# A change to a kernel

A Trainium2 kernel in raw Bass. Each change is traced through the code before it is run; then its result is given, and at the end why.

## The inputs

From the reference program:

~~~python
kernel_name = 'mk_conv_preact_d2_conv_nchw256_r2_c597e8'
~~~

The reference program's inputs, by name, type and shape:

~~~text
x: float32 [4, 128, 112, 112]
L0_conv_ln_gamma: float32 [128]
L0_conv_ln_beta: float32 [128]
L0_conv_w_qkv: float32 [384, 128]
L0_conv_b_qkv: float32 [384]
L0_conv_w_out: float32 [128, 128]
L0_conv_b_out: float32 [128]
L1_conv_Wqkv: float32 [128, 384]
L1_conv_bqkv: float32 [384]
L1_conv_dw_w: float32 [128, 1, 3, 3]
L1_conv_dw_b: float32 [128]
L1_conv_Wproj: float32 [128, 128]
L1_conv_bproj: float32 [128]
L1_conv_bn1_g: float32 [128]
L1_conv_bn1_b: float32 [128]
L1_conv_bn1_m: float32 [128]
L1_conv_bn1_v: float32 [128]
L1_conv_alpha1: float32 [1]
L1_conv_Wfc1: float32 [128, 1024]
L1_conv_bfc1: float32 [1024]
L1_conv_Wfc2: float32 [1024, 128]
L1_conv_bfc2: float32 [128]
L1_conv_bn2_g: float32 [128]
L1_conv_bn2_b: float32 [128]
L1_conv_bn2_m: float32 [128]
L1_conv_bn2_v: float32 [128]
L1_conv_alpha2: float32 [1]
~~~

## The kernel

This version passes the check below. Parts that the changes do not touch are left out, as marked.

~~~python
from contextlib import ExitStack
import numpy as np
import concourse.bass as bass
from concourse import mybir
F32 = mybir.dt.float32
BF16 = mybir.dt.bfloat16
F32R = mybir.dt.float32r
ALU = mybir.AluOpType
ACT = mybir.ActivationFunctionType
AX = mybir.AxisListType
P = 128
NIMG, C, H, W = 4, 128, 112, 112
HW = H * W
WIN, NH, HD = 8, 8, 16
STRIP_ROWS = WIN
STRIPS = H // STRIP_ROWS
STRIP = STRIP_ROWS * W
GROUP_PAIRS = (4, 3)
GROUP_FIRST = (0, 4)
GROUPS = 2 * STRIPS
QUADS = 4
VCOLS = 2 * (HD + 1)
# ... lines 23 to 37 left out
KV_CHUNKS = ((0, 2), (2, 2), (4, 2), (6, 1))
TAPS = [(dy, dx) for dy in range(3) for dx in range(3)]
NTAP = len(TAPS)
GN_EPS, LN_EPS, BN_EPS = 1e-5, 1e-5, 1e-5
VEC = ["gamma", "beta", "bq", "bk", "bout", "dwb", "bproj", "g1", "b1", "m1", "v1", "a1", "bfc2",
       "g2", "b2", "m2", "v2", "a2", "mask_lo", "mask_hi", "bv", "blq"]
NVEC = len(VEC)
WMATS = ["wq", "wk", "wv", "wout", "lwq", "lwk", "lwv", "wproj"]
CMATS = ["ident", "gmat", "cmask", "bias_lk", "bias_lv"]
def build(nc, x_d, vec_d, fc1b_d, dw_d, wm_d, cm_d, w1_d, w2_d, sel_d, out_d):
    with ExitStack() as ctx:
        def sb(name, shape, dt=F32, stack=ctx):
            return stack.enter_context(nc.sbuf_tensor(name, shape, dt))
        def sem(name):
            return ctx.enter_context(nc.semaphore(name))
        ximg = sb("ximg", [P, HW])
        vec = sb("vec", [P, NVEC])
        fc1b = sb("fc1b", [P, NF])
        dw = sb("dw", [P, 9])
        wm = sb("wm", [P, len(WMATS), P])
        cm = sb("cm", [P, len(CMATS), P])
        w1s = [sb(f"w1_{n}", [P, CM], F32R) for n in ("hi", "lo")]
        w2 = sb("w2", [P, NF, P])
        w2s = [sb(f"w2_{n}", [P, NS, P], F32R) for n in ("hi", "lo")]
        lws = [sb(f"lw_{n}", [P, 4, P], F32R) for n in ("hi", "lo")]
        ctxs = [sb(f"ctx_{n}", [P, P], F32R) for n in ("hi", "lo")]
        oring = sb("oring", [P, RING, QW])
        ident16 = sb("ident16", [P, P], BF16)
        sel16 = sb("sel16", [32, 16, P], BF16)
        neghalf = sb("neghalf", [P, 4])
        par = sb("par", [P, 16])
        gstats = sb("gstats", [P, GROUPS, 6])
        mv = sb("mv", [P, 2])
        gmv = sb("gmv", [P, 2])
        gdev = sb("gdev", [P, 2])
        gcoef = sb("gcoef", [P, 4])
# ... lines 74 to 80 stand in the diff
            return vec[:, k:k + n]
        def wmat(name):
            return wm[:, WMATS.index(name), :]
        def cmat(name):
            return cm[:, CMATS.index(name), :]
        PAR = ["bq_s", "bk_lo", "bk_hi", "s1", "B1", "cb", "s2", "B2", "r1", "r2", "K1", "K2"]
        def par_(name):
            k = PAR.index(name)
            return par[:, k:k + 1]
        stack_b = ExitStack()
        xg = sb("xg", [P, 2, 512], F32, stack_b)
        lnst = sb("lnst", [P, 2, 4, 6], F32, stack_b)
        lnmv = sb("lnmv", [P, 2, 4, 2], F32, stack_b)
        lnve = sb("lnve", [P, 2, 4], F32, stack_b)
        lnrs = sb("lnrs", [P, 2, 4], F32, stack_b)
# ... lines 96 to 102 stand in the diff
        rden = sb("rden", [P, 2, 4, 8], F32, stack_b)
        oh = sb("oh", [P, 2, 512], F32, stack_b)
        ot = sb("ot", [P, 2, 512], F32, stack_b)
        ob = sb("ob", [P, 2, 512], F32, stack_b)
        stack_b.close()
        stack_c = ExitStack()
        tfull = sb("tfull", [P, 2, STRIP], F32, stack_c)
        tsth = sb("tsth", [P, 2, STRIP], F32R, stack_c)
        tstl = sb("tstl", [P, 2, STRIP], F32R, stack_c)
        kv = sb("kv", [P, 4, 2, 2, P], F32, stack_c)
        krel = sb("krel", [P, 4, 2, P], F32, stack_c)
        stack_c.close()
        stack_s = ExitStack()
        w1f = sb("w1f", [P, CM], F32, stack_s)
        sel_f = sb("sel_f", [32, 16 * P], F32, stack_s)
        stack_s.close()
        tf = sb("tf", [P, 2, BLOCK])
        tbh = sb("tbh", [P, 2, BLOCK], F32R)
        tbl = sb("tbl", [P, 2, BLOCK], F32R)
        qf = sb("qf", [P, BLOCK])
        qh = sb("qh", [P, 2, BLOCK], F32R)
        ql = sb("ql", [P, 2, BLOCK], F32R)
        dwh = sb("dwh", [P, BLOCK], F32R)
        dwl = sb("dwl", [P, BLOCK], F32R)
        ub = sb("ub", [P, 2, BLOCK])
        t1 = sb("t1", [P, 2, BLOCK])
        t1h = sb("t1h", [P, 2, BLOCK], F32R)
# ... lines 130 to 137 left out
        bank = [ctx.enter_context(nc.psum_tensor(f"bank{n}", [P, 512], F32)) for n in range(8)]
        consts_loaded = sem("consts_loaded")
        x_loaded = [sem(f"x_loaded{n}") for n in range(2)]
        ones_set = sem("ones_set")
        waits_passed = sem("waits_passed")
        consts_cast = sem("consts_cast")
        par_sq = sem("par_sq")
        par_chain = sem("par_chain")
        par_ready = sem("par_ready")
        cb_mm = sem("cb_mm")
        gst_ready = sem("gst_ready")
        gmv_ready = sem("gmv_ready")
        gmean_mm = sem("gmean_mm")
        gdev1 = sem("gdev1")
        gdev_ready = sem("gdev_ready")
        gvar_mm = sem("gvar_mm")
        gvar_ready = sem("gvar_ready")
        grs_ready = sem("grs_ready")
        gcoef_ready = sem("gcoef_ready")
        xg_ready = sem("xg_ready")
        xt_mm = sem("xt_mm")
        lnst_ready = sem("lnst_ready")
        lnmv_ready = sem("lnmv_ready")
        lnve_ready = sem("lnve_ready")
        lnrs_ready = sem("lnrs_ready")
        xc_ready = sem("xc_ready")
        xnt_mm = sem("xnt_mm")
        xn_ready = sem("xn_ready")
        q_mm = sem("q_mm")
        q_ready = sem("q_ready")
        k_mm = sem("k_mm")
# ... lines 169 to 175 stand in the diff
        mt_ready = sem("mt_ready")
        st_mm = sem("st_mm")
        prob_ready = sem("prob_ready")
        pv_mm = sem("pv_mm")
        rden_ready = sem("rden_ready")
        oh_ready = sem("oh_ready")
        ot_mm = sem("ot_mm")
        ot_ready = sem("ot_ready")
        out_mm = sem("out_mm")
        ob_ready = sem("ob_ready")
        x1_ready = sem("x1_ready")
        pad_ready = sem("pad_ready")
        tfull_ready = sem("tfull_ready")
        tsth_ready = sem("tsth_ready")
        tstl_ready = sem("tstl_ready")
        tf_ready = sem("tf_ready")
        tbh_ready = sem("tbh_ready")
        tbl_ready = sem("tbl_ready")
        lq_mm = sem("lq_mm")
        qh_ready = sem("qh_ready")
        ql_ready = sem("ql_ready")
        weights_hi = sem("weights_hi")
        weights_lo = sem("weights_lo")
        kv_mm = sem("kv_mm")
        kv_ready = sem("kv_ready")
# ... lines 201 to 224 left out
        def windows(s, gg):
            w0, n = 2 * GROUP_FIRST[gg], 2 * GROUP_PAIRS[gg]
            a = ximg[:, bass.ds(s * STRIP, STRIP)]
            return a.rearrange("p (r w c) -> p w r c", r=WIN, w=W // WIN)[:, w0:w0 + n]
        def by_window(t, gg):
            n = 2 * GROUP_PAIRS[gg]
            return t[:, 0:64 * n].rearrange("p (w r c) -> p w r c", r=WIN, c=WIN)
        def group_loop(eng, i, step, prologue, epilogue):
            prologue(i * GROUPS)
            def strip(s, g0):
                for gg in range(2):
                    def near(k, g=g0 + gg if g0 is not None else None):
                        return g is None or 0 <= g + k < GROUPS
                    step(i * GROUPS + s * 2 + gg, s, gg, near)
# ... lines 239 to 241 left out
            strip(STRIPS - 1, GROUPS - 2)
            epilogue(i * GROUPS)
# ... lines 244 to 246 left out
                    def near(k, b=b0 + u if b0 is not None else None):
                        return b is None or 0 <= b + k < BLOCKS
# ... lines 249 to 254 left out
        def ring_rows(u):
            return slice(1 + BLOCK_ROWS * u, 1 + BLOCK_ROWS * (u + 1))
# ... lines 257 to 263 left out
        def _(sp):
            for dst, src in ((vec, vec_d), (fc1b, fc1b_d), (dw, dw_d), (wm, wm_d), (cm, cm_d),
                             (w1f, w1_d), (w2, w2_d), (sel_f, sel_d)):
# ... lines 267 to 278 left out
                    s = h * 2 + sp_
                    for bb in range(2):
                        store(i, s * 2 + bb, bb, i * BLOCKS + s * 2 + bb)
                    sp.wait_ge(x_loaded[sp_], (i * (STRIPS // 2) + (STRIPS // 2) + h) * 16)
                    hold(sp)
                    if last:
                        for bb in range(2):
                            sp.wait_ge(y_stored[bb], (i + 1) * (16 * STRIPS))
                    sp.dma_start(ximg[:, bass.ds(s * STRIP, STRIP)],
                                 x_d[bass.ds(i + 1, 1), :, bass.ds(s * STRIP, STRIP)]
                                 .rearrange("a p n -> p (a n)")).then_inc(x_loaded[sp_], 16)
                with sp.Fori(0, STRIPS // 2 - 1) as h:
                    strip(h, 0, False)
                    strip(h, 1, False)
                strip(STRIPS // 2 - 1, 0, False)
                strip(STRIPS // 2 - 1, 1, True)
            with sp.Fori(0, STRIPS) as s:
                for bb in range(2):
                    store(NIMG - 1, s * 2 + bb, bb, (NIMG - 1) * BLOCKS + s * 2 + bb)
            for bb in range(2):
                sp.wait_ge(y_stored[bb], 16 * NIMG * STRIPS)
        @block.gpsimd
        def _(pool):
            g = nc.gpsimd
# ... lines 303 to 309 stand in the diff
            g.tensor_tensor(par_("r1"), par_("s1"), neghalf[:, 0:1], ALU.pow).then_inc(par_chain, 1)
            g.tensor_tensor(par_("r2"), par_("s2"), neghalf[:, 0:1], ALU.pow).then_inc(par_chain, 1)
            def gn_coef(n):
                pool.wait_ge(gvar_ready, n + 1)
                hold(pool)
                g.tensor_tensor(gcoef[:, 0:1], gdev[:, 1:2], neghalf[:, 0:1], ALU.pow).then_inc(grs_ready, 1)
                pool.wait_ge(grs_ready, n + 1)
                hold(pool)
                g.tensor_scalar(gcoef[:, 1:2], gmv[:, 0:1], -1.0, gcoef[:, 0:1], ALU.mult, ALU.mult)\
                    .then_inc(gcoef_ready, 1)
            def ln_rstd(G, gg):
                n = GROUP_PAIRS[gg]
                pool.wait_ge(lnmv_ready, G + 1)
                hold(pool)
                g.tensor_scalar_add(lnve[:, gg, 0:n], lnmv[:, gg, 0:n, 1], LN_EPS).then_inc(lnve_ready, 1)
                pool.wait_ge(lnve_ready, G + 1)
                g.tensor_tensor(lnrs[:, gg, 0:n], lnve[:, gg, 0:n], neghalf[:, 0:n], ALU.pow)\
                    .then_inc(lnrs_ready, 1)
            def prologue(G):
                ln_rstd(G, 0)
                ln_rstd(G + 1, 1)
            def residual(G, s, gg):
                pool.wait_ge(ob_ready, G + 1)
                hold(pool)
                xw = windows(s, gg)
                g.tensor_tensor(xw, xw, by_window(ob[:, gg, :], gg), ALU.add).then_inc(x1_ready, 1)
# ... lines 336 to 340 left out
            def epilogue(G0):
                for gg in range(2):
                    residual(G0 + GROUPS - 2 + gg, STRIPS - 1, gg)
# ... lines 344 to 362 left out
                        g.memset(oring[:, RING - 1, :], 0.0).then_inc(pad_ready, 1)
                    for k in range(NS):
                        pool.wait_ge(hh_ready, B * NS + k + 1)
                        g.tensor_tensor(hl[:, k, :], hf[:, k % 2, :], hh[:, k, :].bitcast(F32),
                                        ALU.subtract).then_inc(hl_ready, 1)
                    if near(1):
                        residual_d(B + 1, b + 1, (u + 1) % 2)
                residual_d(i * BLOCKS, 0, 0)
                block_loop(pool, i, step_d)
        @block.scalar
        def _(act):
            a = nc.scalar
            act.wait_ge(consts_loaded, 16 * NCONST)
            a.activation(w1s[0][:], w1f[:], ACT.Copy)
            for k, j in enumerate(SPLIT_J):
                a.activation(w2s[0][:, k, :], w2[:, j, :], ACT.Copy)
            a.activation(lws[0][:], wm[:, WMATS.index("lwq"):WMATS.index("lwq") + 4, :], ACT.Copy)\
                .then_inc(weights_hi, 1)
            act.wait_ge(par_ready, 1)
            def xn_evac(G, gg):
                n = P * GROUP_PAIRS[gg]
                act.wait_ge(xnt_mm, G + 1)
                a.activation(xn[:, gg, 0:n], bank[5][:, 0:n], ACT.Identity, bias=v("beta"),
                             scale=v("gamma")).then_inc(xn_ready, 1)
# ... lines 387 to 411 stand in the diff
                a.activation(ot[:, gg, 0:n], bank[4][:, 0:n], ACT.Identity, bias=v("bv")).then_inc(ot_ready, 1)
            def ob_evac(G, gg):
                n = P * GROUP_PAIRS[gg]
                act.wait_ge(out_mm, G + 1)
                a.activation(ob[:, gg, 0:n], bank[5][:, 0:n], ACT.Identity, bias=v("bout"))\
                    .then_inc(ob_ready, 1)
            def prologue(G):
                xn_evac(G, 0)
                qk_evac(G, 0)
# ... lines 421 to 426 stand in the diff
                    qk_evac(G + 1, 1 - gg)
# ... lines 428 to 436 stand in the diff
                ob_evac(G0 + GROUPS - 1, 1)
            with act.Fori(0, NIMG) as i:
                group_loop(act, i, step, prologue, epilogue)
                def high_strip(s, sp):
                    act.wait_ge(tfull_ready, i * STRIPS + s + 1)
                    a.activation(tsth[:, sp, :], tfull[:, sp, :], ACT.Copy).then_inc(tsth_ready, 1)
                def strip_c(s):
                    for cc, (_, n) in enumerate(KV_CHUNKS):
                        K = (i * STRIPS + s) * len(KV_CHUNKS) + cc
                        act.wait_ge(kv_ready, K + 1)
                        a.activation(krel[:, cc, 0:n, :], kv[:, cc, 0:n, 0, :], ACT.Relu)\
                            .then_inc(krel_ready, 1)
                high_strip(0, 0)
                with act.Fori(0, STRIPS // 2 - 1) as h:
                    high_strip(h * 2 + 1, 1)
                    strip_c(h * 2)
                    high_strip(h * 2 + 2, 0)
                    strip_c(h * 2 + 1)
                high_strip(STRIPS - 1, 1)
                strip_c(STRIPS - 2)
                strip_c(STRIPS - 1)
                def tb_high(B, bb):
                    act.wait_ge(tf_ready, B + 1)
                    a.activation(tbh[:, bb, :], tf[:, bb, :], ACT.Copy).then_inc(tbh_ready, 1)
                def q_high(B, bb, prev=True, n=4):
# ... lines 462 to 464 left out
                    a.activation(qf[:], bank[n][:, 0:BLOCK], ACT.Relu, bias=v("blq"))
                    a.activation(qh[:, bb, :], bank[n][:, 0:BLOCK], ACT.Relu, bias=v("blq"))\
                        .then_inc(qh_ready, 1)
                def o_read(B, u, prev=True, after=True, n=4):
                    act.wait_ge(o_mm, B + 1)
                    rows = bank[n][:, 0:BLOCK].rearrange("p (r c) -> p r c", c=W)
                    for ring, row in ring_copies(u, prev, after):
                        a.activation(oring[:, ring, 1:W + 1], rows[:, row, :], ACT.Copy)
                    a.activation(oring[:, ring_rows(u), 1:W + 1], rows, ACT.Copy).then_inc(o_ready, 1)
                def dw_high(B):
                    act.wait_ge(tap_ready, (B + 1) * NTAP)
                    a.activation(dwh[:], bank[5][:, 0:BLOCK], ACT.Copy).then_inc(dwh_ready, 1)
                def scaled_x(B, b, bb):
                    a.activation(ub[:, bb, :], ximg[:, bass.ds(b * BLOCK, BLOCK)], ACT.Identity,
                                 bias=gpar[:, 1:2], scale=gpar[:, 0:1]).then_inc(u_ready, 1)
                def t1_high(B, bb):
                    act.wait_ge(t1_ready, B + 1)
                    a.activation(t1h[:, bb, :], t1[:, bb, :], ACT.Copy).then_inc(t1h_ready, 1)
                    a.activation(wb[:, bb, :], t1[:, bb, :], ACT.Identity, bias=par_("K2"),
                                 scale=par_("s2")).then_inc(wb_ready, 1)
                def hidden(B, j):
                    H = B * NF + j
                    act.wait_ge(h_mm, H + 1)
                    if j not in SPLIT_J:
                        a.activation(hw[:, WHOLE_J.index(j), :], bank[j % FC1_BANKS][:, 0:BLOCK], ACT.Gelu,
                                     bias=fc1b[:, j:j + 1]).then_inc(hf_ready, 1)
# ... lines 491 to 494 left out
                    a.activation(hf[:, k % 2, :], bank[j % FC1_BANKS][:, 0:BLOCK], ACT.Gelu,
                                 bias=fc1b[:, j:j + 1]).then_inc(hf_ready, 1)
                    act.wait_ge(hf_ready, H + 1)
                    a.activation(hh[:, k, :], hf[:, k % 2, :], ACT.Copy).then_inc(hh_ready, 1)
# ... lines 499 to 505 left out
                            q_high(B + 4, u % 2)
                        if j == 2 and near(5):
                            tb_high(B + 5, (u + 1) % 2)
                        if j == 5 and near(1):
                            t1_high(B + 1, (u + 1) % 2)
                    if near(4):
                        o_read(B + 4, u, after=near(5))
                B0 = i * BLOCKS
                act.wait_ge(gpar_ready, i + 1)
                tb_high(B0, 0)
                tb_high(B0 + 1, 1)
                q_high(B0, 0, prev=False, n=0)
                tb_high(B0 + 2, 0)
                q_high(B0 + 1, 1, n=1)
                for k in range(2, 4):
                    o_read(B0 + k - 2, k - 2, prev=False, n=4 + k)
                    tb_high(B0 + k + 1, (k + 1) % 2)
                    q_high(B0 + k, k % 2, n=k)
                o_read(B0 + 2, 2, n=6)
                scaled_x(B0, 0, 0)
                dw_high(B0)
                o_read(B0 + 3, 3, n=7)
                t1_high(B0, 0)
                block_loop(act, i, step_d)
        @block.vector
        def _(dve):
            d = nc.vector
            dve.wait_ge(consts_loaded, 16 * NCONST)
            d.tensor_copy(ident16[:], cmat("ident"))
            d.tensor_copy(sel16[:].rearrange("p a b -> p (a b)"), sel_f[:]).then_inc(consts_cast, 1)
            d.tensor_scalar(par_("bq_s"), v("bq"), float(HD) ** -0.5, None, ALU.mult)
            d.tensor_tensor(par_("bk_lo"), v("bk"), v("mask_lo"), ALU.mult)
            d.tensor_tensor(par_("bk_hi"), v("bk"), v("mask_hi"), ALU.mult)
            d.tensor_scalar(par_("s1"), v("v1"), BN_EPS, None, ALU.add).then_inc(par_sq, 1)
            d.tensor_scalar(par_("s2"), v("v2"), BN_EPS, None, ALU.add).then_inc(par_sq, 1)
            dve.wait_ge(ones_set, 5)
            for s in range(2):
                c = (HD + 1) * s + HD
                for b in range(2):
                    d.memset(vx[64 * s:64 * s + 64, b, :, :, c:c + 1], 1.0)
            dve.wait_ge(par_chain, 2)
            d.tensor_tensor(par_("r1"), par_("r1"), v("g1"), ALU.mult)
            d.tensor_tensor(par_("r2"), par_("r2"), v("g2"), ALU.mult).then_inc(par_chain, 1)
            dve.wait_ge(par_chain, 3)
            d.tensor_tensor(par_("B1"), v("m1"), par_("r1"), ALU.mult)
            d.tensor_tensor(par_("B2"), v("m2"), par_("r2"), ALU.mult)
            d.tensor_tensor(par_("s1"), par_("r1"), v("a1"), ALU.add)
            d.tensor_tensor(par_("s2"), par_("r2"), v("a2"), ALU.add).then_inc(par_chain, 1)
            dve.wait_ge(par_chain, 4)
            d.tensor_tensor(par_("B1"), v("b1"), par_("B1"), ALU.subtract)
            d.tensor_tensor(par_("B2"), v("b2"), par_("B2"), ALU.subtract)
            dve.wait_ge(cb_mm, 1)
            d.tensor_tensor(par_("cb"), bank[7][:, 0:1], v("bproj"), ALU.add).then_inc(par_chain, 1)
            dve.wait_ge(par_chain, 5)
            d.scalar_tensor_tensor(par_("K1"), par_("cb"), par_("s1"), par_("B1"), ALU.mult, ALU.add)
            d.scalar_tensor_tensor(par_("K2"), v("bfc2"), par_("s2"), par_("B2"), ALU.mult, ALU.add)\
                .then_inc(par_ready, 1)
            dve.wait_ge(weights_hi, 1)
            d.tensor_tensor(w1s[1][:], w1f[:], w1s[0][:].bitcast(F32), ALU.subtract)
            for k, j in enumerate(SPLIT_J):
                d.tensor_tensor(w2s[1][:, k, :], w2[:, j, :], w2s[0][:, k, :].bitcast(F32), ALU.subtract)
            d.tensor_tensor(lws[1][:], wm[:, WMATS.index("lwq"):WMATS.index("lwq") + 4, :],
                            lws[0][:].bitcast(F32), ALU.subtract).then_inc(weights_lo, 1)
            dve.wait_ge(par_ready, 1)
# ... lines 570 to 585 left out
            def ln_stats(G, gg):
                n = GROUP_PAIRS[gg]
                dve.wait_ge(xt_mm, G + 1)
                for t in range(n):
                    m = d.bn_stats(lnst[:, gg, t, :], bank[5][:, P * t:P * t + P])
                m.then_inc(lnst_ready, 1)
                dve.wait_ge(lnst_ready, G + 1)
                hold(dve)
                for t in range(n):
                    m = d.bn_aggr(lnmv[:, gg, t, :], lnst[:, gg, t, :])
                m.then_inc(lnmv_ready, 1)
            def ln_norm(G, gg):
                n = GROUP_PAIRS[gg]
                dve.wait_ge(lnrs_ready, G + 1)
                for t in range(n):
                    m = d.tensor_scalar(xc[:, gg, P * t:P * t + P], bank[5][:, P * t:P * t + P],
                                        lnmv[:, gg, t, 0:1], lnrs[:, gg, t:t + 1], ALU.subtract, ALU.mult)
                m.then_inc(xc_ready, 1)
            def v_evac(G, gg):
                n = GROUP_PAIRS[gg]
                dve.wait_ge(v_mm, G + 1)
                for w2 in range(2):
                    for s in range(2):
                        src = bank[4][64 * w2:64 * w2 + 64, 0:P * n]\
                            .rearrange("p (t j s d) -> p t j s d", j=QUADS, s=2, d=HD)[:, :, :, s, :]
# ... lines 611 to 622 stand in the diff
                    m = d.tensor_reduce(mx[:, gg, 8 * b:8 * b + 8],
                                        bank[b][:].rearrange("p (e k) -> p e k", k=64), AX.X, ALU.max)
                m.then_inc(max_ready, 1)
            def mt_evac(G, gg):
                dve.wait_ge(mt_mm, G + 1)
                d.tensor_copy(mt16[:, gg, :], bank[4][0:32, 0:64].bitcast(BF16)).then_inc(mt_ready, 1)
            def normalise(G, gg, h):
                k = min(2, GROUP_PAIRS[gg] - 2 * h)
                dve.wait_ge(pv_mm, G * 2 + 1 + h)
                src = bank[6 + h][:, 0:k * QUADS * VCOLS].rearrange("p (t e c) -> p t e c", e=8, c=HD + 1)
                d.reciprocal(rden[:, gg, 2 * h:2 * h + k, :], src[:, :, :, HD]).then_inc(rden_ready, 1)
                dve.wait_ge(rden_ready, G * 2 + 1 + h)
                r = rden[:, gg, 2 * h:2 * h + k, :].unsqueeze(3).to_broadcast([P, k, 8, HD])
                dst = oh[:, gg, 2 * P * h:2 * P * h + P * k].rearrange("p (t e c) -> p t e c", e=8, c=HD)
                d.tensor_tensor(dst, src[:, :, :, 0:HD], r, ALU.mult).then_inc(oh_ready, 1)
            def prologue(G):
                gn_apply(G, 0, 0)
                gn_apply(G + 1, 0, 1)
# ... lines 641 to 647 stand in the diff
                dve.wait_ge(x1_ready, G)
                for h in range(2):
                    src = ximg[:, bass.ds(s * STRIP + h * BLOCK, BLOCK)]
# ... lines 651 to 659 stand in the diff
                if near(-1):
                    normalise(G - 1, 1 - gg, 1)
# ... lines 662 to 668 stand in the diff
                    v_evac(G + 1, 1 - gg)
                if gg == 1 and near(-2):
                    strip_stats(s - 1, G - 1)
            def epilogue(G0):
                normalise(G0 + GROUPS - 1, 1, 0)
                normalise(G0 + GROUPS - 1, 1, 1)
                strip_stats(STRIPS - 1, G0 + GROUPS).then_inc(gst_ready, 1)
            def loaded_stats(s):
                for h in range(2):
                    src = ximg[:, bass.ds(s * STRIP + h * BLOCK, BLOCK)]
                    m = d.bn_stats(gstats[:, bass.ds(s * 2 + h, 1), :].rearrange("p a c -> p (a c)"), src)
                return m
            for s in range(STRIPS):
                dve.wait_ge(x_loaded[s % 2], 16 * (s // 2 + 1))
                m = loaded_stats(s)
            m.then_inc(gst_ready, 1)
            def image(i, next_image):
                group_norm(i * 2)
                dve.wait_ge(gcoef_ready, i * 2 + 1)
                hold(dve)
                group_loop(dve, i, step, prologue, epilogue)
                group_norm(i * 2 + 1)
                dve.wait_ge(gcoef_ready, i * 2 + 2)
                hold(dve)
                def norm_strip(s, sp, reuse=True):
                    if reuse:
# ... lines 695 to 697 left out
                def strip_c(s):
                    for cc, (_, n) in enumerate(KV_CHUNKS):
                        dve.wait_ge(kv_mm, (i * STRIPS + s) * len(KV_CHUNKS) + cc + 1)
                        src = bank[2 + cc][:, 0:2 * P * n].rearrange("p (t c) -> p t c", c=2 * P)
                        bias = cm[:, CMATS.index("bias_lk"):CMATS.index("bias_lk") + 2, :]\
                            .rearrange("p (a b) c -> p a (b c)", a=1).to_broadcast([P, n, 2 * P])
                        d.tensor_tensor(kv[:, cc, 0:n].rearrange("p t b c -> p t (b c)"), src, bias,
# ... lines 705 to 746 left out
                def mix(B, bb):
                    dve.wait_ge(u_ready, B + 1)
                    dve.wait_ge(proj_mm, B + 1)
                    d.scalar_tensor_tensor(t1[:, bb, :], bank[4][:, 0:BLOCK], par_("s1"), ub[:, bb, :],
# ... lines 751 to 755 left out
                def finish(B, s, bb, reuse):
                    if reuse:
# ... lines 758 to 760 left out
                    d.scalar_tensor_tensor(yb[:, bb, :], bank[6 + bb][:, 0:BLOCK], par_("s2"), xw[:, bb, :],
# ... lines 762 to 792 left out
                d.tensor_scalar(gpar[:, 0:1], gcoef[:, 0:1], par_("s1"), None, ALU.mult)
                d.scalar_tensor_tensor(gpar[:, 1:2], gcoef[:, 1:2], par_("s1"), par_("K1"), ALU.mult,
# ... lines 795 to 831 left out
        def _(pe):
            mm = nc.tensor.matmul
            tr = nc.tensor.transpose
            pe.wait_ge(consts_loaded, 16 * NCONST)
            pe.wait_ge(consts_cast, 1)
            mm(bank[7][:, 0:1], wmat("wproj"), v("dwb"), start=True, stop=True).then_inc(cb_mm, 1)
            pe.wait_ge(weights_lo, 1)
            def group_norm(n):
                pe.wait_ge(gmv_ready, n + 1)
                mm(bank[7][:, 0:2], cmat("gmat"), mv[:], start=True, stop=True).then_inc(gmean_mm, 1)
                pe.wait_ge(gdev_ready, n + 1)
                mm(bank[7][:, 2:3], cmat("gmat"), gdev[:, 0:1], start=True, stop=True).then_inc(gvar_mm, 1)
            def ln_transpose(G, gg):
                pe.wait_ge(xg_ready, G + 1)
                for t in range(GROUP_PAIRS[gg]):
                    m = tr(bank[5][:, P * t:P * t + P], xg[:, gg, P * t:P * t + P], cmat("ident"))
                m.then_inc(xt_mm, 1)
            def ln_back(G, gg):
                pe.wait_ge(xc_ready, G + 1)
                for t in range(GROUP_PAIRS[gg]):
                    m = tr(bank[5][:, P * t:P * t + P], xc[:, gg, P * t:P * t + P], cmat("ident"))
                m.then_inc(xnt_mm, 1)
            def project_q(G, gg):
                n = P * GROUP_PAIRS[gg]
                pe.wait_ge(xn_ready, G + 1)
                mm(bank[4][:, 0:n], wmat("wq"), xn[:, gg, 0:n], start=True, stop=True).then_inc(q_mm, 1)
            def project_k(G, gg):
                n = P * GROUP_PAIRS[gg]
                mm(bank[5][:, 0:n], wmat("wk"), xn[:, gg, 0:n], start=True, stop=True).then_inc(k_mm, 1)
            def project_v(G, gg):
                for t in range(GROUP_PAIRS[gg]):
# ... lines 863 to 871 stand in the diff
                               q16[:, gg, w, 2 * jj:2 * jj + 2, :].rearrange("p j q -> p (j q)"),
                               k16[:, gg, w, :, :].rearrange("p s k -> p (s k)"), start=True, stop=True)
                m.then_inc(smax_mm, 1)
# ... lines 875 to 889 stand in the diff
                    t, w2 = w // 2, w % 2
                    for j in range(QUADS):
                        c = (t % 2) * QUADS * VCOLS + j * VCOLS
                        m = mm(bank[6 + h][64 * w2:64 * w2 + 64, c:c + VCOLS], prob[:, w, j, :],
                               vx[:, gg, w, j, :], start=True, stop=True)
                m.then_inc(pv_mm, 1)
            def out_transpose(G, gg):
                pe.wait_ge(oh_ready, G * 2 + 2)
                for t in range(GROUP_PAIRS[gg]):
                    m = tr(bank[4][:, P * t:P * t + P], oh[:, gg, P * t:P * t + P], cmat("ident"))
                m.then_inc(ot_mm, 1)
            def out_project(G, gg):
                n = P * GROUP_PAIRS[gg]
                pe.wait_ge(ot_ready, G + 1)
                mm(bank[5][:, 0:n], wmat("wout"), ot[:, gg, 0:n], start=True, stop=True).then_inc(out_mm, 1)
            def prologue(G):
                ln_transpose(G, 0)
                ln_back(G, 0)
                project_q(G, 0)
                project_k(G, 0)
                pe.wait_ge(k_ready, G + 1)
                project_v(G, 0)
                ln_transpose(G + 1, 1)
# ... lines 913 to 921 stand in the diff
                    out_project(G - 2, gg)
                if near(1):
                    if not near(-2):
                        pe.wait_ge(v_ready, G + 1)
                    project_q(G + 1, ng)
# ... lines 927 to 963 stand in the diff
                pe.wait_ge(ob_ready, G)
                out_project(G, 1)
            with pe.Fori(0, NIMG) as i:
                group_norm(i * 2)
                group_loop(pe, i, step, prologue, epilogue)
                group_norm(i * 2 + 1)
                pe.wait_ge(ob_ready, (i + 1) * GROUPS)
                def lkv(s, sp, cc):
                    t0, n = KV_CHUNKS[cc]
                    for t in range(n):
                        c = slice(P * (t0 + t), P * (t0 + t) + P)
                        for k, (x, w) in enumerate(((tsth, lws[0]), (tsth, lws[1]), (tstl, lws[0]))):
                            if cc == 0 and t == 0 and k == 2:
                                pe.wait_ge(tstl_ready, i * STRIPS + s + 1)
                            m = mm(bank[2 + cc][:, 2 * P * t:2 * P * t + 2 * P], x[:, sp, c],
                                   w[:, 1:3, :].rearrange("p a b -> p (a b)"), start=(k == 0), stop=(k == 2))
                    m.then_inc(kv_mm, 1)
                def context(K, cc, first=False, last=False):
                    n = KV_CHUNKS[cc][1]
                    pe.wait_ge(krel_ready, K + 1)
                    for t in range(n):
                        m = mm(bank[6][:, 0:P], krel[:, cc, t, :], kv[:, cc, t, 1, :],
                               start=(first and t == 0), stop=(last and t == n - 1), skip_group_check=True)
                    m.then_inc(ctx_mm, 1)
# ... lines 988 to 1002 left out
                def split_mm(out, w, x, start=True, stop=True):
                    mm(out, w[0], x[0], start=start, stop=False)
                    mm(out, w[1], x[0], start=False, stop=False)
                    return mm(out, w[0], x[1], start=False, stop=stop)
# ... lines 1007 to 1027 left out
                def fc2(B, bb, j):
# ... lines 1029 to 1035 left out
                    else:
                        pe.wait_ge(hf_ready, B * NF + j + 1)
                        m = mm(out, w2[:, j, :], hw[:, WHOLE_J.index(j), :], start=first, stop=last)
# ... lines 1039 to 1070 left out
_HEAD_ORDER = np.concatenate([np.arange(HD) + HD * (j + 4 * s) for j in range(QUADS) for s in range(2)])
def _constants():
# ... lines 1073 to 1075 left out
    head = np.arange(P) // HD
    cmask = (head[:, None] == head[None, :]).astype(np.float32) * np.float32(HD ** -0.5)
# ... lines 1078 to 1080 left out
    mask_lo = ((np.arange(P) // HD) % 2 == 0).astype(np.float32)
# ... lines 1082 to 1129 left out
~~~

## The check

Each version is built for the chip and then run in the instruction-level simulator with its race detector on. The run must end, and the outputs must be finite and agree with the reference within bounds. A version can fail by a data race, a semaphore race, a deadlock, NaN or inf, wrong values, a read of memory that it has not written, or a refusal by the build. The simulator fills memory that was never written with NaN and refuses most reads of bytes that still belong to an earlier tile.

## Change 1, to the kernel above

~~~diff
--- before.py
+++ after.py
@@ -74,7 +74,7 @@
         ctxm = sb("ctxm", [P, P])
         gpar = sb("gpar", [P, 2])
         vx = sb("vx", [P, 2, 8, QUADS, VCOLS])
-        qbd = sb("qbd", [P, 2, 8, QUADS, 64])
+        q16 = sb("q16", [P, 2, 8, QUADS, 64], BF16)
         mx = sb("mx", [P, 2, 32], BF16)
         def v(name, n=1):
             k = VEC.index(name)
@@ -96,7 +96,7 @@
         xc = sb("xc", [P, 2, 512], F32, stack_b)
         xn = sb("xn", [P, 2, 512], F32, stack_b)
         kx = sb("kx", [P, 2, 8, 2, 64], F32, stack_b)
-        q16 = sb("q16", [P, 2, 8, QUADS, 64], BF16, stack_b)
+        qx = sb("qx", [P, 2, 512], F32, stack_b)
         k16 = sb("k16", [P, 2, 8, 2, 64], BF16, stack_b)
         mt16 = sb("mt16", [32, 2, P], BF16, stack_b)
         prob = sb("prob", [P, 8, QUADS, 64], F32, stack_b)
@@ -169,7 +169,8 @@
         k_ready = sem("k_ready")
         v_mm = sem("v_mm")
         v_ready = sem("v_ready")
-        qk16_ready = sem("qk16_ready")
+        q16_ready = sem("q16_ready")
+        k16_ready = sem("k16_ready")
         smax_mm = sem("smax_mm")
         max_ready = sem("max_ready")
         mt_mm = sem("mt_mm")
@@ -303,7 +304,7 @@
             g.memset(neghalf[:], -0.5).then_inc(ones_set, 1)
             g.memset(vx[:], 0.0).then_inc(ones_set, 1)
             g.memset(mx[:], 0.0).then_inc(ones_set, 1)
-            g.memset(qbd[:], 0.0).then_inc(ones_set, 1)
+            g.memset(q16[:], 0.0).then_inc(ones_set, 1)
             g.memset(oring[:], 0.0).then_inc(ones_set, 1)
             pool.wait_ge(ones_set, 5)
             pool.wait_ge(par_sq, 2)
@@ -387,25 +388,26 @@
             def qk_evac(G, gg):
                 n = P * GROUP_PAIRS[gg]
                 act.wait_ge(q_mm, G + 1)
-                for j in range(QUADS):
-                    r = slice(32 * j, 32 * j + 32)
-                    m = a.activation(qbd[r, gg, 0:n // 64, j, :],
-                                     bank[4][r, 0:n].rearrange("p (w q) -> p w q", q=64), ACT.Identity,
-                                     bias=par_("bq_s")[r], scale=float(HD) ** -0.5)
-                m.then_inc(q_ready, 1)
+                a.activation(qx[:, gg, 0:n], bank[4][:, 0:n], ACT.Identity, bias=par_("bq_s"),
+                             scale=float(HD) ** -0.5).then_inc(q_ready, 1)
                 act.wait_ge(k_mm, G + 1)
                 kp = bank[5][:, 0:n].rearrange("p (w k) -> p w k", k=64)
                 a.activation(kx[:, gg, 0:n // 64, 0, :], kp, ACT.Identity, bias=par_("bk_lo"),
                              scale=v("mask_lo"))
                 a.activation(kx[:, gg, 0:n // 64, 1, :], kp, ACT.Identity, bias=par_("bk_hi"),
                              scale=v("mask_hi")).then_inc(k_ready, 1)
+                act.wait_ge(q_ready, G + 1)
+                for j in range(QUADS):
+                    r = slice(32 * j, 32 * j + 32)
+                    m = a.activation(q16[r, gg, 0:n // 64, j, :],
+                                     qx[r, gg, 0:n].rearrange("p (w q) -> p w q", q=64), ACT.Copy)
+                m.then_inc(q16_ready, 1)
             def exps(G, gg):
-                for b in range(GROUP_PAIRS[gg]):
-                    if b % 2 == 0:
-                        act.wait_ge(st_mm, G * 2 + 1 + b // 2)
-                    m = a.activation(prob[:, 2 * b:2 * b + 2].rearrange("p w j q -> p (w j q)"), bank[b][:],
-                                     ACT.Exp)
-                m.then_inc(prob_ready, 1)
+                n = 2 * GROUP_PAIRS[gg]
+                act.wait_ge(st_mm, G + 1)
+                for j in range(QUADS):
+                    a.activation(prob[:, 0:n, j, :], bank[j][:, 0:64 * n].rearrange("p (w q) -> p w q", q=64),
+                                 ACT.Exp).then_inc(prob_ready, 1)
             def ot_evac(G, gg):
                 n = P * GROUP_PAIRS[gg]
                 act.wait_ge(ot_mm, G + 1)
@@ -421,6 +423,7 @@
                 xn_evac(G + 1, 1)
             def step(G, s, gg, near):
                 if near(-2):
+                    ot_evac(G - 2, gg)
                     act.wait_ge(lnrs_ready, G + 1)
                     ob_evac(G - 2, gg)
                 if near(1):
@@ -428,9 +431,8 @@
                 exps(G, gg)
                 if near(2):
                     xn_evac(G + 2, gg)
-                if near(-1):
-                    ot_evac(G - 1, 1 - gg)
             def epilogue(G0):
+                ot_evac(G0 + GROUPS - 2, 0)
                 act.wait_ge(x1_ready, G0 + GROUPS - 2)
                 ob_evac(G0 + GROUPS - 2, 0)
                 ot_evac(G0 + GROUPS - 1, 1)
@@ -611,12 +613,10 @@
                         dst = vx[64 * s:64 * s + 64, gg, w2:2 * n:2, :, (HD + 1) * s:(HD + 1) * s + HD]
                         m = d.tensor_copy(dst, src)
                 m.then_inc(v_ready, 1)
-            def cast_qk(G, gg):
+            def cast_k(G, gg):
                 n = GROUP_PAIRS[gg]
-                dve.wait_ge(q_ready, G + 1)
-                d.tensor_copy(q16[:, gg, 0:2 * n], qbd[:, gg, 0:2 * n])
                 dve.wait_ge(k_ready, G + 1)
-                d.tensor_copy(k16[:, gg, 0:2 * n], kx[:, gg, 0:2 * n]).then_inc(qk16_ready, 1)
+                d.tensor_copy(k16[:, gg, 0:2 * n], kx[:, gg, 0:2 * n]).then_inc(k16_ready, 1)
             def maxima(G, gg):
                 dve.wait_ge(smax_mm, G + 1)
                 for b in range(GROUP_PAIRS[gg]):
@@ -641,7 +641,7 @@
                 ln_stats(G, 0)
                 ln_norm(G, 0)
                 ln_stats(G + 1, 1)
-                cast_qk(G, 0)
+                cast_k(G, 0)
                 ln_norm(G + 1, 1)
                 v_evac(G, 0)
             def strip_stats(s, G):
@@ -651,9 +651,9 @@
                     m = d.bn_stats(gstats[:, bass.ds(s * 2 + h, 1), :].rearrange("p a c -> p (a c)"), src)
                 return m
             def step(G, s, gg, near):
+                maxima(G, gg)
                 if near(2):
                     gn_apply(G + 2, s + 1, gg)
-                maxima(G, gg)
                 if near(-1):
                     normalise(G - 1, 1 - gg, 0)
                 mt_evac(G, gg)
@@ -662,7 +662,7 @@
                 if near(2):
                     ln_stats(G + 2, gg)
                 if near(1):
-                    cast_qk(G + 1, 1 - gg)
+                    cast_k(G + 1, 1 - gg)
                 if near(2):
                     ln_norm(G + 2, gg)
                 if near(1):
@@ -863,9 +863,12 @@
                     m = mm(bank[4][:, P * t:P * t + P], xn[:, gg, P * t:P * t + P], wmat("wv"),
                            start=True, stop=True)
                 m.then_inc(v_mm, 1)
-            def score_rows(G, gg):
-                pe.wait_ge(qk16_ready, G + 1)
+            def score_rows(G, gg, reuse):
+                pe.wait_ge(q16_ready, G + 1)
+                pe.wait_ge(k16_ready, G + 1)
                 for w in range(2 * GROUP_PAIRS[gg]):
+                    if reuse and w % 2 == 0:
+                        pe.wait_ge(prob_ready, G * QUADS + w // 2 + 1 - QUADS)
                     for jj in range(2):
                         c = 256 * (w % 2) + P * jj
                         m = mm(bank[w // 2][:, c:c + P],
@@ -875,15 +878,18 @@
             def transpose_maxima(G, gg):
                 pe.wait_ge(max_ready, G + 1)
                 tr(bank[4][0:32, 0:64].bitcast(BF16), mx[:, gg, :], ident16[:]).then_inc(mt_mm, 1)
-            def score_cols(G, gg, h):
-                for w in range(4 * h, min(4 * h + 4, 2 * GROUP_PAIRS[gg])):
-                    c = 256 * (w % 2)
-                    for jj in range(2):
-                        mm(bank[w // 2][:, c + P * jj:c + P * jj + P], sel16[:, 2 * w + jj, :], mt16[:, gg, :],
-                           start=(jj == 0), stop=True, skip_group_check=True)
-                    m = mm(bank[w // 2][:, c:c + 256], kx[:, gg, w, :, :].rearrange("p s k -> p (s k)"),
-                           qbd[:, gg, w, :, :].rearrange("p j q -> p (j q)"), start=False, stop=True,
+            def score_cols(G, gg):
+                pe.wait_ge(mt_ready, G + 1)
+                for w in range(2 * GROUP_PAIRS[gg]):
+                    c = slice(64 * w, 64 * w + 64)
+                    for j in range(QUADS):
+                        mm(bank[j][:, c], sel16[:, 2 * w + j // 2, :],
+                           mt16[:, gg, 64 * (j % 2):64 * (j % 2) + 64], start=(w == 0), stop=True,
                            skip_group_check=True)
+                    for j in range(QUADS):
+                        r = slice(32 * j, 32 * j + 32)
+                        m = mm(bank[j][:, c], kx[r, gg, w, :, :].rearrange("p s k -> p (s k)"),
+                               qx[r, gg, c], start=False, stop=True, skip_group_check=True)
                 m.then_inc(st_mm, 1)
             def attend(G, gg, h):
                 for w in range(4 * h, min(4 * h + 4, 2 * GROUP_PAIRS[gg])):
@@ -913,9 +919,14 @@
                 ln_back(G + 1, 1)
             def step(G, s, gg, near):
                 ng = 1 - gg
+                score_rows(G, gg, near(-1))
+                if near(-2):
+                    pe.wait_ge(v_ready, G + 1)
+                    out_transpose(G - 2, gg)
                 if near(-1):
-                    pe.wait_ge(prob_ready, G)
-                score_rows(G, gg)
+                    pe.wait_ge(prob_ready, G * QUADS)
+                    pe.wait_ge(v_ready, G)
+                    attend(G - 1, ng, 0)
                 if near(1):
                     pe.wait_ge(xn_ready, G + 2)
                 if near(-2):
@@ -927,37 +938,24 @@
                     if near(-2):
                         pe.wait_ge(ob_ready, G - 1)
                     project_k(G + 1, ng)
-                if near(-1):
-                    pe.wait_ge(prob_ready, G)
-                    pe.wait_ge(v_ready, G)
-                    if near(-2):
-                        pe.wait_ge(oh_ready, G * 2 - 2)
-                    attend(G - 1, ng, 0)
-                if near(1):
                     pe.wait_ge(q_ready, G + 2)
-                else:
-                    pe.wait_ge(ot_ready, G - 1)
                 transpose_maxima(G, gg)
                 if near(-1):
                     attend(G - 1, ng, 1)
                 if near(2):
                     pe.wait_ge(k_ready, G + 2)
                     ln_transpose(G + 2, gg)
-                pe.wait_ge(mt_ready, G + 1)
-                score_cols(G, gg, 0)
+                score_cols(G, gg)
+                if near(2):
+                    ln_back(G + 2, gg)
                 if near(1):
                     project_v(G + 1, ng)
-                score_cols(G, gg, 1)
-                if near(2):
-                    ln_back(G + 2, gg)
-                if near(-1):
-                    if near(1):
-                        pe.wait_ge(v_ready, G + 2)
-                    out_transpose(G - 1, ng)
             def epilogue(G0):
                 G = G0 + GROUPS - 1
+                out_transpose(G - 1, 0)
+                pe.wait_ge(ob_ready, G - 1)
                 out_project(G - 1, 0)
-                pe.wait_ge(prob_ready, G + 1)
+                pe.wait_ge(prob_ready, (G + 1) * QUADS)
                 attend(G, 1, 0)
                 attend(G, 1, 1)
                 out_transpose(G, 1)
~~~

### Trace

1. The hunks, in order.
- Buffers: `qbd` (fp32, persistent, zeroed) goes; `q16` (BF16, persistent) takes its place; `qx` [P,2,512] fp32 enters `stack_b`.
- Semaphores: `qk16_ready` splits into `q16_ready` (ACT) and `k16_ready` (DVE).
- Pool: the memset moves to `q16`.
- ACT: `qk_evac` writes `qx`, then `q16` by quadrants; `exps` goes bank by bank over j, four `prob_ready` increments per group; `ot_evac(G - 2)` opens the step.
- DVE: `cast_qk` becomes `cast_k`; `maxima` moves ahead of `gn_apply`.
- PE: `score_rows` gains per-bank waits; `score_cols` is one call over banks 0-3 by j; `out_transpose(G - 2)` moves to the step's start; waits and epilogue are rewritten.

2. Space. Persistent bytes fall by 16384 − 8192 and `stack_b` by 8192 − 4096, so nothing grows. `kx` keeps its offset in the stack; later members move down 4096.

3. Is `q16` zero off the diagonal? `g.memset(q16[:], 0.0)` is one of the five `ones_set` increments. DVE waits for 5 before it raises `par_ready`, and ACT waits for `par_ready` before its first `q16` write. Being outside `stack_b`, the zeros survive the other phases. ACT writes only `q16[r, ..., j, :]`.

4. Inside `qk_evac`, `qx` is written and then read by the same engine. `act.wait_ge(q_ready, G + 1)` stands between, which covers completion. The Copy has no bias and takes SBUF to BF16 SBUF, 32 partitions at 0/32/64/96, as the old PSUM evacuation did.

5. Arithmetic of `score_cols`. The old columns were 128·jj + 64·(j%2) + q. The new `sel16[:, 2 * w + j // 2, :]` with `mt16[:, gg, 64 * (j % 2):...]` picks the same max for j. The old contraction was over 128 rows with `qbd` zero outside quadrant j; the new one is over rows r only, with the same terms. Output is [2 × 64 keys, 64 q] at `c = 64w` in bank j. `exps` reads `bank[j][:, 0:64 * n]` as (w q) into `prob[:, 0:n, j, :]`, and `attend` reads `prob[:, w, j, :]`. Layout agrees for n = 8 and n = 6.

6. Do the flags keep sums? In bank j, w=0 `sel16` has start, clearing the whole bank's bits, then sets columns 0-63; `kx` adds. For w=1, start is False, columns 64-127 have clear bits, so the selector overwrites and `kx` adds. No second start comes in that group. This is the Trainium skill's PSUM idiom: `first_mm` only on the first matmul in a bank × quadrant, disjoint columns after.

7. Row tiles. The selector runs on rows 0-31 and `kx[r]` on rows 32j, both into bank j. The Trainium skill's PSUM page warns that different row tiles must not write one bank at the same time. Can they? Order per w: sel0, sel1, sel2, sel3, kx0, kx1, kx2, kx3. The four adjacent `kx` go to four banks. The closest pair on one bank from different tiles is sel3 and kx3: kx0 sits between them on sel3's own row tile, so it must stream after sel3, and kx3 starts after kx0, as matmuls start and end in program order (TensorE page). In the next window sel1 on tile 0 follows kx0 and sel0, while kx1, kx2, kx3 start within a few ns of kx0. The spacing keeps banks apart, though by timing and not by a wait. Row position 96 is among the legal positions. This stays the residual risk.

8. Banks 0-3 across groups. `score_rows(G)` waits `prob_ready` ≥ 4G + w//2 − 3. For G=1: w=0 needs 1, w=2 needs 2, w=4 needs 3; each is the exp of that very bank from G=0. Bank 3 is not touched when gg=1 until `score_cols`, after `wait_ge(prob_ready, G * QUADS)` = 4. For G=2 the waits are 5..8. G=0 has no reuse. `maxima` reads end before `mt_ready`, which `score_cols` awaits. All increments come from ACT in order, so no other increment can meet them.

9. Bank 4 in a middle step G. `project_v(G)` is followed by `wait_ge(v_ready, G + 1)` before `out_transpose(G - 2)`; `out_project` waits `ot_ready` G−1 before `project_q(G + 1)`; `q_ready` G+2 precedes `transpose_maxima`; `mt_ready` precedes `project_v(G + 1)`. At G=0 and 1, `if not near(-2)` gives the `v_ready` wait. At G=27 there is no `project_q`; the removed `else` wait on `ot_ready` 26 is the one `out_project(25)` already makes.

10. Bank 5. `xn_ready` G+2 precedes `out_project(G - 2)`, `ob_ready` G−1 precedes `project_k`, `k_ready` G+2 precedes `ln_transpose(G + 2)`. At G=27, `project_k(27)` was read before `k16_ready` 28, awaited in `score_rows`.

11. Bank 6 lost its `oh_ready` 2G−2 wait. `out_transpose(G - 2)` itself waits `oh_ready` (G−2)·2+2 = 2G−2, before `attend(G - 1, ng, 0)`. At G=1 no normalise of this image precedes.

12. Buffer reuse. `exps(G)` overwrites `prob` after `st_mm` G+1, which follows both attends of G−1 on PE. `qk_evac(G + 1)` rewrites `qx` and `kx` slots after `q_mm`/`k_mm` G+2, later on PE than `score_cols(G - 1)` and `score_rows(G - 1)`; the latter waited `k16_ready` G, so `cast_k(G - 1)` had read `kx`. `oh` slot gg is rewritten after `pv_mm` of G, later than `out_transpose(G - 2)`. `qx`'s stack region goes to phase C only past the second `group_norm`, behind PE and ACT.

13. Deadlock. Step G: PE needs `q16_ready`, `prob_ready` from ACT step G−1, and `v_ready`, `oh_ready` from DVE step G−1; those rest on PE step G−1. ACT's `ot_evac(G - 2)` follows `out_transpose`, which precedes PE's `ot_ready` wait. `transpose_maxima` needs `maxima`, now first on DVE. DVE's `normalise(…, 0)` needs `attend` h=0, issued before the transpose; `mt_evac` precedes `normalise(…, 1)`. `ln_transpose` needs `gn_apply(G + 2)`, which sits before `mt_evac`. No cycle. Some of `gn_apply` and of the Pool step is left out, and the diff does not alter them.

14. Epilogue, G=27: `out_transpose(26)` waits `oh_ready` 54; bank 4's last content was read before `mt_ready`. `ob_ready` 26 frees bank 5, ACT's epilogue opens with `ot_evac(26)`, then `prob_ready` 112 gates `attend(27)`. Increments match: 28 of `ot_mm` per image.

15. Weighing: no fault followed to an end. The riskiest new access is the row-tiled `kx[r]` matmul into the selector's bank, closed by the loop order `for j` selectors then `for j` products with starts in program order. The forecast is a pass, with doubt left on the row tiles.

Verdict before the run: it passes the check (chance of passing: 79 in 100).

### Result

The version failed with a data race.

~~~text
PsumBankConflict: PSUM bank conflict (core 0): PE WRITE(bank1) and the earlier PE WRITE(bank1) both use PSUM bank 1, partitions 0-31, and nothing orders them: the earlier instruction is PE instruction #48 and engine PE is only synchronized with PE instructions through #42. PSUM collision: two Tensor Engine matmuls from different row tiles (stationary operands at SBUF partitions 0 and 32, tiling mode 32x128) write the same PSUM bank quadrant (partitions 0-127 and 0-127) without ordering. The PE array runs different row tiles of one tiling mode concurrently; on trn2 this is NRT error 1004 (PSUM_COLLISION) at 4 or more fp32 columns per matmul and silently wrong sums at 1-2 columns.
Prior Instruction I-5378 :  PE Matmult out=[dt.float32@bank1_set:[[512, 128], [1, 64]]] in=[dt.bfloat16@mt16_set+64:[[256, 32], [1, 64]], dt.bfloat16@sel16_set:[[2048, 32], [1, 128]]] start_tensor_calc=True stop_tensor_calc=True tile_size=(32, 128) tile_position=(0, 0) 
Current Instruction I-5382 :  PE Matmult out=[dt.float32@bank1_set:[[512, 128], [1, 64]]] in=[dt.float32@qx_set+32768:[[1024, 32], [1, 64]], dt.float32@kx_set+65536:[[2048, 32], [1, 128]]] start_tensor_calc=False stop_tensor_calc=True tile_size=(32, 128) tile_position=(32, 0) 
  Fil
~~~

## Trying a fix

Step 7 named this fault: I-5378 is `sel1` on row tile 0, I-5382 `kx1` on row tile 32, both into bank1, unordered. The next window's selectors race earlier products likewise. All selectors must complete before any product: finish their loop first, then one semaphore wait. The message is cut off.

~~~diff
--- before.py
+++ after.py
@@ -172,4 +172,5 @@
         q16_ready = sem("q16_ready")
         k16_ready = sem("k16_ready")
+        sel_mm = sem("sel_mm")
         smax_mm = sem("smax_mm")
         max_ready = sem("max_ready")
@@ -884,7 +885,11 @@
                     c = slice(64 * w, 64 * w + 64)
                     for j in range(QUADS):
-                        mm(bank[j][:, c], sel16[:, 2 * w + j // 2, :],
-                           mt16[:, gg, 64 * (j % 2):64 * (j % 2) + 64], start=(w == 0), stop=True,
-                           skip_group_check=True)
+                        m = mm(bank[j][:, c], sel16[:, 2 * w + j // 2, :],
+                               mt16[:, gg, 64 * (j % 2):64 * (j % 2) + 64], start=(w == 0), stop=True,
+                               skip_group_check=True)
+                m.then_inc(sel_mm, 1)
+                pe.wait_ge(sel_mm, G + 1)
+                for w in range(2 * GROUP_PAIRS[gg]):
+                    c = slice(64 * w, 64 * w + 64)
                     for j in range(QUADS):
                         r = slice(32 * j, 32 * j + 32)
~~~

The last selector's increment completes after every earlier selector, so no product can meet one; afterwards bank j sees only row tile 32j. Each bank's sole start still comes first, and the products add where selectors set the bits. `sel_mm` rises once per group, matching `G + 1`, and its own wait orders the next increment. One more semaphore and a second fault hidden behind the first are the remaining risks; a pass is likely. Chance of passing: 86 in 100.

The patched version passed the check.

The run confirms the patch in the simulator; it was not run on a chip. The one `sel_mm` wait cures the race and keeps the change. It gives up overlap between early products and later selectors. "All selectors must complete before any product" is too strong: bank 0's selectors and products share a row tile, and a completion wait between the selectors and the products of each of banks 1 to 3, whichever of the two comes first, would do. The printed code shows no other place to mend.

## Why change 1 failed

The deciding rule stands in the Trainium skill's PSUM page: matmuls from different row tiles may not write one bank at the same time, and software must order them. Queue order is not enough between row tiles of one tiling mode that write the same PSUM bank and quadrant. Before the change each product contracted `kx` with `qbd` over all 128 partitions, so it shared the selector's rows and was no separate row tile of the selector's mode.

On trn2 the skill page measures error 1004 at four or more fp32 columns; these write 64. Whether this spacing would collide on a chip was not run.

The trace in hindsight. Step 7 found the place and the rule, then closed it wrongly: "The spacing keeps banks apart, though by timing and not by a wait." It argued that sel3 and kx3 are separated by kx0. That puts kx3's start after kx0's, and so after sel3 has streamed in, but not after sel3 has drained into PSUM. Tiles at different rows overlap by design, with starts about 4 ns apart, so it does not show that sel3's writes have ended when kx3 begins. Nor is the danger confined to that pair: for every j above 0, sel_j and kx_j lie four matmuls apart in program order, as do kx_j and the next window's sel_j. The failing `score_cols` has no wait after `mt_ready`; the printed loop showed that. Step 15 then weighed this as residual doubt and named issue order as the closing line.

Step 6's rule on the accumulation flags holds, but the flags do not order the writes of different row tiles. The patched version keeps those flags and adds the order with `sel_mm`.

To carry over. When two matmuls from different row tiles of one tiling mode write the same PSUM bank and quadrant, whether or not they accumulate, look for a completion wait between them, or give each row tile its own bank; starting in program order does not order row tiles.
